# A change to a kernel

A Trainium2 kernel in Tile. Each change is traced through the code before it is run; then its result is given, and at the end why.

## The inputs

The reference program's inputs, by name, type and shape:

~~~text
x: float32 [4, 512, 256]
ctx_1024: float32 [4, 512, 256]
L0_attn_norm_w: float32 [2, 256]
L0_attn_in_proj_w: float32 [2, 1024, 256]
L0_attn_conv_w: float32 [2, 512, 4]
L0_attn_conv_b: float32 [2, 512]
L0_attn_x_proj_w: float32 [2, 48, 512]
L0_attn_dt_w: float32 [2, 512, 16]
L0_attn_dt_b: float32 [2, 512]
L0_attn_A_log: float32 [2, 512, 16]
L0_attn_Dp: float32 [2, 512]
L0_attn_out_w: float32 [2, 256, 512]
L0_xattn_Wq: float32 [256, 256]
L0_xattn_bq: float32 [256]
L0_xattn_Wk: float32 [256, 256]
L0_xattn_bk: float32 [256]
L0_xattn_Wv: float32 [256, 256]
L0_xattn_bv: float32 [256]
L0_xattn_Wo: float32 [256, 256]
L0_xattn_bo: float32 [256]
L0_ffn_Wg: float32 [256, 8]
L0_ffn_Wu: float32 [8, 256, 512]
L0_ffn_Wd: float32 [8, 512, 256]
L0_ffn_W1: float32 [256, 512]
L0_ffn_W2: float32 [512, 256]
~~~

## The kernel

This version passes the check below. Parts that the changes do not touch are left out, as marked.

~~~python
from contextlib import ExitStack
import numpy as np
import concourse.bass as bass
import concourse.tile as tile
from concourse import mybir
from concourse._compat import with_exitstack
from concourse.masks import make_identity
F32 = mybir.dt.float32
I32 = mybir.dt.int32
AF = mybir.ActivationFunctionType
ALU = mybir.AluOpType
AX = mybir.AxisListType
PSUM = bass.MemoryType.PSUM
P = 128
B, L, D = 4, 512, 256
KD = D // P
TB = L // P
NL = 2
EI = 512
NE = EI // P
NS = 16
RK = 16
DBC = RK + 2 * NS
KC = 4
# ... lines 25 to 27 left out
NH, HD = 16, 16
HS = 32
NG = NH * HS // P
QSCALE = 1.0 / float(np.sqrt(HD))
NX = 8
FF = 512
NF = FF // P
NTB = B * TB
TOP = 2
ROWS = B * L
NB = B * L * TOP // P + NX - 1
SPARE = NX
RW = D + 1
C_CW, C_CB, C_DTB, C_DP = 0, KC, KC + 1, KC + 2
NPC = KC + 3
# ... lines 43 to 48 stand in the diff
def decoder_layer(
    ctx: ExitStack,
    tc: tile.TileContext,
    x,
    ctxT,
    norm_w,
    in_wT,
    chan,
    a_log,
    xp_wT,
    dt_wT,
    out_wT,
# ... lines 61 to 74 left out
):
    nc = tc.nc
    const = ctx.enter_context(tc.tile_pool(name="const", bufs=1))
    small = ctx.enter_context(tc.tile_pool(name="small", bufs=4))
    xs = const.tile([P, B, TB, D], F32, name="xs")
    ident = const.tile([P, P], F32, name="ident")
    make_identity(nc, ident)
# ... lines 82 to 89 left out
    def layernorm(dst, src):
# ... lines 91 to 96 left out
        for t in range(TB):
            nc.vector.tensor_scalar(
                dst[:, t, :], src[:, t, :], mv[:, t, 0:1], rstd[:, t : t + 1], ALU.subtract, ALU.mult
            )
    def transposed(psum, dst, src, evacuate):
        for k in range(KD):
            pt = psum.tile([P, L], F32, tag="mm", name="pt")
            for t in range(TB):
                nc.tensor.transpose(pt[:, t * P : (t + 1) * P], src[:, t, k * P : (k + 1) * P], ident)
            evacuate(dst[:, k, :], pt, k)
    def by_halves(dst, pt, k):
        if k % 2 == 0:
            nc.scalar.copy(dst, pt)
        else:
            nc.vector.tensor_copy(dst, pt)
    kept = ctx.enter_context(tc.tile_pool(name="kept", bufs=1, space=bass.MemoryType.DRAM))
# ... lines 113 to 115 left out
    rows_in = kept.tile([NX * ROWS + SPARE * P, RW], F32, name="rows_in")
    rows_out = kept.tile([NB * P + TOP * B * L, D], F32, name="rows_out")
    def queries(b, bank, new, wqs, bqs):
        xn = new([P, TB, D], "xn")
# ... lines 120 to 128 left out
        nc.gpsimd.tensor_tensor(low, low, rstd, ALU.mult)
        yield True
        for t in range(TB):
            nc.scalar.activation(
                xn[:, t, :], xs[:, b, t, :], AF.Identity, bias=low[:, t : t + 1], scale=rstd[:, t : t + 1]
            )
        yield True
        xnT = new([P, KD, L], "xnT")
        for k in range(KD):
            pt = bank("pt")
            for t in range(TB):
                nc.tensor.transpose(pt[:, t * P : (t + 1) * P], xn[:, t, k * P : (k + 1) * P], ident)
            yield True
            nc.scalar.copy(xnT[:, k, :], pt)
            yield False
        qs = new([P, KD, L], "qs")
        for m in range(KD):
            pq = bank("pq")
            for k in range(KD):
                nc.tensor.matmul(
                    pq, wqs[:, k, m * P : (m + 1) * P], xnT[:, k, :], start=(k == 0), stop=(k == KD - 1)
                )
            yield True
            nc.scalar.activation(qs[:, m, :], pq, AF.Identity, bias=bqs[:, m : m + 1], scale=QSCALE)
            yield False
        nc.sync.dma_start(blocks(kept_q[b]), qs)
        yield False
    def chained(*steps):
        for s in steps:
            yield from s
    with ExitStack() as ph:
        hold = ph.enter_context(tc.tile_pool(name="ssm_hold", bufs=1))
        wp = ph.enter_context(tc.tile_pool(name="ssm_w", bufs=1))
        wp2 = ph.enter_context(tc.tile_pool(name="ssm_w2", bufs=2))
# ... lines 163 to 175 stand in the diff
        for q in range(NQ):
            rows = slice(q * QP, (q + 1) * QP)
            nc.vector.tensor_copy(joined[rows], ident[rows, rows])
        beta = ps_beta.tile([P, 2, L], F32, name="beta")
        nc.vector.memset(beta, BETA)
        nc.vector.memset(beta[:, :, 0:1], 0.0)
        decays = [hold.tile([P, 2, L], F32, name=f"decay{i}") for i in range(4)]
        for dA in decays:
            nc.vector.memset(dA[:, :, 0:1], 0.0)
# ... lines 185 to 198 stand in the diff
            nc.sync.dma_start(nw, norm_w[l].rearrange("(k p) -> p k", p=P), allow_slow_non_contiguous=True)
            inw = [None, None]
            inw[0] = wp.tile([P, KD, EI], F32, name="inw0")
            nc.sync.dma_start(inw[0], blocks(in_wT[l])[:, :, :EI])
            chn = wp.tile([P, NE, NPC], F32, name="chn")
            nc.sync.dma_start(chn, blocks(chan[l]))
            xpw = wp.tile([P, NE, DBC], F32, name="xpw")
            nc.sync.dma_start(xpw, blocks(xp_wT[l]))
            dtw = wp.tile([RK, EI], F32, name="dtw")
# ... lines 208 to 220 stand in the diff
                if l == 0:
                    nc.gpsimd.tensor_scalar(dst, ident, column, None, ALU.mult)
                else:
                    nc.scalar.activation(dst, ident, AF.Copy, scale=column)
            for e in range(NE):
                for k in range(KC):
                    scaled(taps[:, e, k, :], chn[:, e, C_CW + k : C_CW + k + 1])
                scaled(diagD[:, e, :], chn[:, e, C_DP : C_DP + 1])
        made = {}
        stored = set()
        def bank(name):
            return ps.tile([P, L], F32, tag="mm", name=name)
        def inner(l, half, xnT, m):
            pp = bank("pp")
            for k in range(KD):
                nc.tensor.matmul(
                    pp,
                    weights[l][1][half][:, k, m * P : (m + 1) * P],
                    xnT[:, k, :],
                    start=(k == 0),
                    stop=(k == KD - 1),
                )
            return pp
# ... lines 244 to 254 stand in the diff
                    st = small.tile([P, nc.vector.BN_STATS_DIM], F32, name="st")
                    nc.vector.bn_stats(st, xt[:, t, :])
                    nc.vector.bn_aggr(mv[:, t, :], st)
                low = small.tile([P, TB], F32, name="low")
                nc.vector.tensor_scalar_mul(low, mv[:, :, 0], -1.0)
                rstd = inv_sqrt(mv[:, :, 1])
                rms = small.tile([P, TB], F32, name="rms")
                nc.gpsimd.tensor_tensor(rms, rstd, rstd, ALU.mult)
                nc.gpsimd.tensor_tensor(rms, rms, mv[:, :, 1], ALU.mult)
                nc.gpsimd.tensor_scalar(rms, rms, EPS, None, ALU.add)
                nc.gpsimd.tensor_tensor(rms, rms, neghalf, ALU.pow)
                nc.gpsimd.tensor_tensor(low, low, rstd, ALU.mult)
                both = small.tile([P, TB, 2], F32, name="both")
                nc.gpsimd.tensor_tensor(both[:, :, 0], rstd, rms, ALU.mult)
                nc.gpsimd.tensor_tensor(both[:, :, 1], low, rms, ALU.mult)
# ... lines 270 to 272 left out
                xn = pre1.tile([P, TB, D], F32, tag="big", name="xn")
                for t in range(TB):
                    nc.scalar.activation(
                        xn[:, t, :], xt[:, t, :], AF.Identity, bias=both[:, t, 1:2], scale=both[:, t, 0:1]
                    )
                yield
                for _ in range(4 if b > 0 else 0):
                    yield
            else:
                if b == 0:
                    diagonals(l)
# ... lines 284 to 290 stand in the diff
                nc.vector.tensor_scalar_mul(ssq, ssq, 1.0 / D)
                rstd = inv_sqrt(ssq)
                yield
                for t in range(TB):
                    nc.scalar.activation(xn[:, t, :], cur[:, t, :], AF.Copy, scale=rstd[:, t : t + 1])
                yield
                yield
            xnT = pre1.tile([P, KD, L], F32, name="xnT")
            pts = []
            for k in range(KD):
                pts.append(bank("pt"))
                for t in range(TB):
                    nc.tensor.transpose(pts[k][:, t * P : (t + 1) * P], xn[:, t, k * P : (k + 1) * P], ident)
            yield
            for k in range(KD):
                nc.scalar.activation(xnT[:, k, :], pts[k], AF.Copy, scale=nw[:, k : k + 1])
            if l == 0:
                for t in range(TB):
# ... lines 309 to 315 stand in the diff
                    pps.append(inner(l, 0, xnT, 2 * i + j))
                    yield
                    nc.scalar.copy(xpads[j][:, PAD:], pps[j])
                pcs = []
                for j in range(2):
                    pcs.append(bank("pc"))
                    for k in range(KC):
                        nc.tensor.matmul(
                            pcs[j],
                            taps[:, 2 * i + j, k, :],
                            xpads[j][:, k : k + L],
                            start=(k == 0),
                            stop=(k == KC - 1),
# ... lines 329 to 362 stand in the diff
                big = pre1.tile([P, 2, L], F32, name="big")
                u = pre1.tile([P, 2, L], F32, name="u")
                for j in range(2):
                    bias = chn[:, 2 * i + j, C_DTB : C_DTB + 1]
                    nc.scalar.activation(u[:, j, :], pas[2 * i + j], AF.Abs, bias=bias)
                    nc.scalar.activation(big[:, j, :], pas[2 * i + j], AF.Relu, bias=bias)
# ... lines 369 to 374 stand in the diff
                ln = pre1.tile([P, 2, L], F32, name="ln")
                nc.scalar.activation(ln, w, AF.Ln)
                yield
                nc.scalar.activation(w, w, AF.Identity, bias=1.0, scale=-1.0)
                sums = []
                for j in range(2):
                    sums.append(bank("sum"))
                    terms = (w, u, ln, big)
                    for k, t in enumerate(terms):
# ... lines 384 to 403 stand in the diff
                pz = inner(l, 1, made[s][4], e)
                yield
# ... lines 406 to 412 stand in the diff
            wide = made[s][2]
            copies[i] = []
            for k, name in enumerate(("deltas", "dxs")):
                t = ring2.tile([P, 2, L], F32, name=name)
                src = wide[k, e * P + q * QP : e * P + (q + 2) * QP, :].rearrange("(a p) t -> p a t", a=2)
                for r in range(NQ):
# ... lines 419 to 441 stand in the diff
                beta.rearrange("p n t -> p (n t)"),
                entering.pop(u).rearrange("p n t -> p (n t)"),
                0.0,
# ... lines 445 to 454 stand in the diff
                ALU.add,
# ... lines 456 to 482 stand in the diff
            z = made[s][0]
            gated = z[e // 2][:, e % 2, :]
            nc.vector.tensor_tensor(gated, ys.pop((s, e)), gated, ALU.mult)
            if e < NE - 1:
                return
            made.pop(s)
# ... lines 489 to 497 stand in the diff
                for i in range(2):
                    for k in range(NE):
                        nc.tensor.matmul(
                            po[:, i, :],
                            z[k // 2][:, k % 2, (t + i) * P : (t + i + 1) * P],
                            outw[:, k, :],
                            start=(k == 0),
                            stop=(k == NE - 1),
                        )
                yield
                cur = xs[:, b, t : t + 2, :]
                nc.vector.tensor_tensor(cur, cur, po, ALU.add)
# ... lines 510 to 526 stand in the diff
            wqk = wp.tile([P, KD, EI], F32, name="inw0")
            nc.sync.dma_start(wqk[:, :, :D], blocks(wqT))
            nc.sync.dma_start(wqk[:, :, D:], blocks(wkT))
            bqs = wp.tile([P, KD], F32, name="nw")
            nc.sync.dma_start(bqs, bq)
            nc.scalar.mul(bqs, bqs, QSCALE)
            bks = small.tile([P, KD], F32, name="bks")
            nc.sync.dma_start(bks, bk)
            room = wp.tile([P, NE, KC, P], F32, name="taps").rearrange("p e k q -> p (e k q)")
            wv = room[:, : KD * D].rearrange("p (k d) -> p k d", k=KD)
            nc.sync.dma_start(wv, blocks(wvT))
            vs = room[:, 2 * D : 6 * D].rearrange("p (t d) -> p t d", t=TB)
            bvs = room[:1, 6 * D : 7 * D]
            nc.sync.dma_start(bvs, bv.unsqueeze(0))
            ones = room[:1, 7 * D : 7 * D + P]
            nc.vector.memset(ones, 1.0)
            where = {"xn": "big", "xnT": "u", "qs": "w"}
            for b in range(B):
                cT = pre1.tile([P, KD, L], F32, tag="ln", name="cT")
                nc.sync.dma_start(cT, blocks(ctxT[b]))
                if b < B - 1:
                    for later in queries(
                        b, bank, lambda shape, name: pre1.tile(shape, F32, tag=where[name], name=name), wqk, bqs
                    ):
                        if later:
# ... lines 552 to 554 left out
                ks = pre1.tile([P, KD, L], F32, tag="xnT", name="ks")
                for m in range(KD):
                    pk = bank("pk")
# ... lines 558 to 566 left out
                    nc.scalar.activation(ks[:, m, :], pk, AF.Identity, bias=bks[:, m : m + 1])
                nc.sync.dma_start(blocks(kept_k[b]), ks)
                for t in range(0, TB, 2):
                    pv = ps.tile([P, 2, D], F32, tag="mm", name="pv")
                    for i in range(2):
                        for k in range(KD):
                            nc.tensor.matmul(
                                pv[:, i, :],
                                cT[:, k, (t + i) * P : (t + i + 1) * P],
                                wv[:, k, :],
                                start=(k == 0),
                                stop=False,
                            )
                        nc.tensor.matmul(pv[:, i, :], ones, bvs, start=False, stop=True)
# ... lines 581 to 591 stand in the diff
                        next(background)
                    background = chained(background, prologue(*steps[1]))
                else:
                    for _ in background:
                        pass
# ... lines 597 to 627 stand in the diff
        finished(*pairs[-1][:2])
        for _ in projections.pop():
            pass
    route = ctx.enter_context(tc.tile_pool(name="route", bufs=1))
    route2 = ctx.enter_context(tc.tile_pool(name="route2", bufs=2))
    dram = ctx.enter_context(tc.tile_pool(name="tables", bufs=1, space=bass.MemoryType.DRAM))
    wgs = route.tile([P, KD, NX], F32, name="wgs")
    nc.sync.dma_start(wgs, blocks(wg))
    ties_to = route.tile([P, NX, NX], F32, name="ties_to")
    nc.gpsimd.memset(ties_to, 1.0)
    nc.gpsimd.affine_select(
# ... lines 639 to 643 left out
        pattern=[[1, NX], [-1, NX]],
# ... lines 645 to 658 left out
    region = route.tile([P, NX], F32, name="region")
    nc.gpsimd.iota(region, pattern=[[ROWS, NX]], base=1, channel_multiplier=0, allow_small_or_imprecise_dtypes=True)
    chain = route.tile([P, NX, TB], F32, name="chain")
# ... lines 662 to 679 left out
    def apart(sent, others):
        for o in others:
            tc.declare_no_dep(sent, o, reason="rows of their own")
        others.append(sent)
    def behind(reader, writers):
        for w in writers:
            tc.add_manual_dep(
# ... lines 687 to 689 left out
                reason="rows of any of them",
            )
    scatters = []
    xnTs = [route.tile([P, KD, L], F32, name=f"xnT{b}") for b in range(B)]
    sel = route.tile([P, B, TB, NX], F32, name="sel")
    rank = route.tile([P, B, TB, NX], F32, name="rank")
    place = route.tile([P, B, TB, NX], F32, name="place")
    portion = route.tile([P, B, TB, 2], F32, name="portion")
    counts = [route.tile([P, NX], F32, name=f"counts{b}") for b in range(B + 1)]
    nc.vector.memset(counts[0], 0.0)
    unit_row = route.tile([P, 1], F32, name="unit_row")
    nc.vector.tensor_reduce(
        unit_row, ident.rearrange("p (j r) -> p j r", r=HS)[:, :, HD : HD + 1].rearrange("p j o -> p o j"), AX.X, ALU.add
    )
    def routed(b, bank):
        one = [P, TB, NX]
        two = [P, TB, NX, NX]
        row = [route2.tile([P, TB, RW], F32, name=f"row{c}") for c in range(TOP)]
        xn = row[0][:, :, :D]
# ... lines 709 to 718 left out
        for t in range(TB):
            nc.vector.tensor_scalar(
                xn[:, t, :], xs[:, b, t, :], mv[:, t, 0:1], rstd[:, t : t + 1], ALU.subtract, ALU.mult
# ... lines 722 to 724 left out
        nc.gpsimd.tensor_copy(row[1][:, :, :D], xn)
        for k in range(KD):
            pt = bank("pt")
            for t in range(TB):
                nc.tensor.transpose(pt[:, t * P : (t + 1) * P], xn[:, t, k * P : (k + 1) * P], ident)
            yield True
            by_halves(xnTs[b][:, k, :], pt, k)
            yield False
        pg = bank("pg")
        for t in range(TB):
            for k in range(KD):
                nc.tensor.matmul(
                    pg[:, t * NX : (t + 1) * NX],
# ... lines 738 to 743 left out
        logits = pg[:, : TB * NX].rearrange("p (t e) -> p t e", e=NX)
# ... lines 745 to 747 left out
        nc.vector.tensor_tensor(prob, logits, stat.unsqueeze(2).to_broadcast(one), ALU.subtract)
        nc.scalar.activation(prob, prob, AF.Exp)
        yield False
        nc.vector.tensor_reduce(stat, prob, AX.X, ALU.add)
        nc.vector.reciprocal(stat, stat)
        nc.vector.tensor_tensor(prob, prob, stat.unsqueeze(2).to_broadcast(one), ALU.mult)
        theirs = prob.unsqueeze(2).to_broadcast(two)
        own = prob.unsqueeze(3).to_broadcast(two)
# ... lines 756 to 759 left out
        nc.vector.tensor_tensor(ties, ties, ties_to.unsqueeze(1).to_broadcast(two), ALU.mult)
        yield False
        nc.vector.tensor_tensor(ahead, theirs, own, ALU.is_gt)
        nc.vector.tensor_tensor(ahead, ahead, ties, ALU.add)
        yield False
        mine = sel[:, b]
        nc.vector.tensor_reduce(mine, ahead, AX.X, ALU.add)
        nc.vector.tensor_scalar(mine, mine, 1.5, None, ALU.is_lt)
        yield False
        pc = bank("pc")
        n = TB * NX
# ... lines 771 to 774 left out
        tot = small.tile([P, NX, TB], F32, name="tot")
        nc.vector.tensor_copy(tot, pc[:, n : 2 * n].rearrange("p (t e) -> p e t", e=NX))
        run = small.tile([P, NX, TB], F32, name="run")
        nc.vector.tensor_tensor_scan(
            run.rearrange("p e t -> p (e t)"),
# ... lines 780 to 782 left out
            ALU.mult,
            ALU.add,
        )
        nc.vector.tensor_tensor(counts[b + 1], counts[b], run[:, :, TB - 1], ALU.add)
        nc.vector.tensor_tensor(run, run, tot, ALU.subtract)
        nc.vector.tensor_tensor(run, run, counts[b].unsqueeze(2).to_broadcast([P, NX, TB]), ALU.add)
        nc.vector.tensor_tensor(
            rank[:, b],
            pc[:, :n].rearrange("p (t e) -> p t e", e=NX),
            run.rearrange("p e t -> p t e"),
            ALU.add,
# ... lines 794 to 796 left out
        nc.vector.tensor_tensor(here, rank[:, b], region.unsqueeze(1).to_broadcast(one), ALU.add)
        nc.vector.tensor_tensor(here, here, mine, ALU.mult)
        pl = small.tile([P, 2, TB], F32, name="pl")
        nc.vector.tensor_reduce(pl[:, 0], here, AX.X, ALU.max)
        nc.vector.tensor_reduce(pl[:, 1], here, AX.X, ALU.add)
        nc.vector.tensor_tensor(pl[:, 1], pl[:, 1], pl[:, 0], ALU.subtract)
        at = small.tile([P, 2, TB], I32, name="at")
        nc.vector.tensor_scalar(at, pl, 1.0, None, ALU.subtract)
        for c in range(TOP):
            for t in range(TB):
                sent = nc.gpsimd.indirect_dma_start(
                    rows_in,
# ... lines 809 to 811 left out
                    bounds_check=NX * ROWS - 1,
# ... lines 813 to 816 left out
        nc.vector.tensor_tensor(share, mine, prob, ALU.mult)
        nc.vector.tensor_reduce(stat, share, AX.X, ALU.add)
        nc.vector.reciprocal(stat, stat)
        nc.vector.tensor_tensor(share, share, stat.unsqueeze(2).to_broadcast(one), ALU.mult)
        hit = small.tile(one, F32, name="hit")
        for c in range(2):
            nc.vector.tensor_tensor(hit, here, pl[:, c].unsqueeze(2).to_broadcast(one), ALU.is_equal)
            nc.vector.tensor_tensor(hit, hit, share, ALU.mult)
            nc.vector.tensor_reduce(portion[:, b, :, c], hit, AX.X, ALU.add)
            yield False
    def together(*steps):
        steps = list(steps)
        while steps:
            for s in list(steps):
                if next(s, steps) is steps:
                    steps.remove(s)
    att_act = ctx.enter_context(tc.tile_pool(name="att_act", bufs=2))
    att_w = ctx.enter_context(tc.tile_pool(name="att_w", bufs=1))
    wo = att_w.tile([P, KD, D], F32, name="wo")
    nc.sync.dma_start(wo, blocks(woT))
    up = att_w.tile([P, KD, FF], F32, name="up")
    nc.sync.dma_start(up, blocks(w1))
    dn = att_w.tile([P, NF, D], F32, name="dn")
    nc.sync.dma_start(dn, blocks(w2))
    bos = att_w.tile([P, D], F32, name="bos")
    nc.sync.dma_start(bos, bo.partition_broadcast(P))
    def projected(b, un, bank, ts=range(TB)):
        for t in ts:
            tok = slice(t * P, (t + 1) * P)
            pn = bank("pn")
            for g in range(NG):
                nc.tensor.transpose(pn[:, g * P : (g + 1) * P], un[:, g, tok], ident)
# ... lines 849 to 852 left out
            on = att_act.tile([P, NH, HD], F32, name="on")
            nc.vector.tensor_tensor(on, heads[:, :, :HD], rec.unsqueeze(2).to_broadcast([P, NH, HD]), ALU.mult)
            flat = on.rearrange("p h d -> p (h d)")
            yield False
            pb = bank("pb")
            for k in range(KD):
                nc.tensor.transpose(pb[:, k * P : (k + 1) * P], flat[:, k * P : (k + 1) * P], ident)
            yield True
            oT = att_act.tile([P, KD, P], F32, name="oT")
            nc.scalar.copy(oT, pb[:, : KD * P].rearrange("p (k q) -> p k q", k=KD))
            yield False
            po = bank("po")
# ... lines 865 to 867 left out
            nc.vector.tensor_tensor(xs[:, b, t, :], xs[:, b, t, :], po[:, :D], ALU.add)
            yield False
    with ExitStack() as ph:
        wp = ph.enter_context(tc.tile_pool(name="att_hold", bufs=1))
        ring = ph.enter_context(tc.tile_pool(name="att_ring", bufs=2))
        exps = ph.enter_context(tc.tile_pool(name="att_exp", bufs=5))
        ps = ph.enter_context(tc.tile_pool(name="att_ps", bufs=3, space=PSUM))
        ps_o = ph.enter_context(tc.tile_pool(name="att_ps_o", bufs=1, space=PSUM))
        ph.enter_context(tc.manual_schedule())
        qpads, kpads, vpads, tops = [], [], [], []
        for i in range(2):
            q = wp.tile([P, NG, L], F32, name=f"qpad{i}")
            nc.gpsimd.memset(q, 0.0)
            qpads.append(q)
            k = wp.tile([P, NG, L], F32, name=f"kpad{i}")
            nc.vector.tensor_copy(
                k.rearrange("p g l -> p (g l)"), unit_row.to_broadcast([P, NG * L])
            )
            kpads.append(k)
        for i in range(2):
            t = wp.tile([P, TB, P], F32, name=f"tops{i}")
            nc.vector.memset(t, 0.0)
            tops.append(t)
            v = wp.tile([P, TB, NH, HS], F32, name=f"vpad{i}")
            nc.vector.memset(v, 0.0)
            nc.gpsimd.memset(v[:, :, :, HD : HD + 1], 1.0)
            vpads.append(v)
        wqs = wp.tile([P, KD, D], F32, name="wqs")
        nc.sync.dma_start(wqs, blocks(wqT))
        bqs = wp.tile([P, KD], F32, name="bqs")
        nc.sync.dma_start(bqs, bq)
        nc.scalar.mul(bqs, bqs, QSCALE)
        def fetched(b):
            k, q = kpads[b % 2], qpads[b % 2]
            for dst, src in ((k, kept_k[b]), (q, kept_q[b])):
                rows = src.rearrange("(g j r) t -> j r g t", j=P // HS, r=HD)
                for j in range(P // HS):
                    nc.sync.dma_start(dst[j * HS : j * HS + HD], rows[j])
            v = ring.tile([P, TB, NH, HD], F32, tag="wide", name="v")
            nc.sync.dma_start(v.rearrange("p t h d -> p t (h d)"), blocks(kept_v[b]))
# ... lines 908 to 911 left out
        def bank(name):
            return ps_o.tile([P, L], F32, tag="mm", name=name)
        LEAD = 10
        lowered = {}
        def flipped(u):
            b, g = divmod(u, NG)
            pt = bank("pt")
# ... lines 919 to 936 left out
        held = None
        between = queries(B - 1, bank, lambda shape, name: ring.tile(shape, F32, tag="wide", name=name), wqs, bqs)
        un, outs, at = {}, {}, {}
        n = B * NG * 8
        for s in range(-LEAD, n + 2):
# ... lines 942 to 944 left out
            if k == 2 and g == 0 and 0 <= b < B:
                un[b] = att_act.tile([P, NG, L], F32, name="un")
                if b > 0:
                    for _ in between:
                        held = None
                    between = chained(projected(b - 1, un[b - 1], bank), routed(b - 1, bank))
# ... lines 951 to 985 left out
                a = exps.tile([P, 2, L], F32, name="at")
# ... lines 987 to 1002 left out
        for _ in between:
            pass
    with ExitStack() as ph:
        hold = ph.enter_context(tc.tile_pool(name="ffn_hold", bufs=1))
        act2 = ph.enter_context(tc.tile_pool(name="ffn_act2", bufs=2))
        act3 = ph.enter_context(tc.tile_pool(name="ffn_act3", bufs=3))
        act6 = ph.enter_context(tc.tile_pool(name="ffn_act6", bufs=6))
        ps = ph.enter_context(tc.tile_pool(name="ffn_ps", bufs=2, space=PSUM))
# ... lines 1011 to 1016 left out
        def shared(b):
# ... lines 1018 to 1030 left out
            for t in range(TB):
# ... lines 1032 to 1040 left out
                xt = xs[:, b, t, :]
                nc.vector.tensor_tensor(xt, xt, pw[:, :D], ALU.add)
                yield
        def placed():
            wide = [P, NX, NTB]
# ... lines 1046 to 1073 left out
        def bank(name):
            return ps.tile([P, L], F32, tag=next(turns), name=name)
        together(projected(B - 1, un[B - 1], bank, (0, 2)), projected(B - 1, un[B - 1], bank, (1, 3)))
        two = [shared(0), shared(1)]
        for i, _ in enumerate(routed(B - 1, bank)):
# ... lines 1079 to 1083 left out
        got, turned, risen, flipped, targets, experts = {}, {}, {}, {}, {}, {}
# ... lines 1085 to 1095 left out
        def turn(i):
            xg = got.pop(i)
            pt = ps.tile([P, L], F32, tag="turn", name="pt")
# ... lines 1099 to 1102 left out
            turned[i] = act2.tile([P, D], F32, name="xgT")
# ... lines 1104 to 1157 left out
        def combined(b):
            for c in range(TOP):
                first = NB * P + (c * B + b) * L
# ... lines 1161 to 1164 left out
                for t in range(TB):
                    xt = xs[:, b, t, :]
# ... lines 1167 to 1212 left out
def kernel(**inputs):
# ... lines 1214 to 1217 left out
    for name, a in _arranged({k: np.asarray(v) for k, v in inputs.items()}).items():
        a = np.ascontiguousarray(a)
        arrays[f"in_{name}_dram"] = a
        args.append(nc.dram_tensor(f"in_{name}_dram", a.shape, mybir.dt.from_np(a.dtype), kind="ExternalInput").ap())
    args.append(nc.dram_tensor("out_0_dram", (B, L, D), F32, kind="ExternalOutput").ap())
# ... lines 1223 to 1226 left out
~~~

## The check

Each version is built for the chip and then run in the instruction-level simulator with its race detector on. The run must end, and the outputs must be finite and agree with the reference within bounds. A version can fail by a data race, a semaphore race, a deadlock, NaN or inf, wrong values, a read of memory that it has not written, or a refusal by the build. The simulator fills memory that was never written with NaN and refuses most reads of bytes that still belong to an earlier tile. Tile gives a tile its slot at its first write; tiles of one tag take their slots in the order in which the code first writes them, while other ready work may be reordered; a deadlock over slots is found when the kernel is built.

## Change 1, to the kernel above

~~~diff
--- before.py
+++ after.py
@@ -43,6 +43,12 @@
 NQ = 4
 QP = P // NQ
 SQ = NS // NQ
+CHUNKS = (0, 104, 206, 308, 410, L)
+NCH = len(CHUNKS) - 1
+CW = CHUNKS[1]
+CR = NQ + CHUNKS[2] - CHUNKS[1]
+FIRST = [max(0, c - NQ) for c in CHUNKS[:-1]]
+TURNS = ("ffhfh",) * 4 + ("fhfhf",) * 3 + ("hfhff",)
 def blocks(ap):
     return ap.rearrange("(c p) f -> p c f", p=P)
 @with_exitstack
@@ -163,13 +169,14 @@
         dram = ph.enter_context(tc.tile_pool(name="ssm_dram", bufs=2, space=bass.MemoryType.DRAM))
         pre1 = ph.enter_context(tc.tile_pool(name="ssm_pre1", bufs=1))
         pre2 = ph.enter_context(tc.tile_pool(name="ssm_pre2", bufs=2))
-        pre3 = ph.enter_context(tc.tile_pool(name="ssm_pre3", bufs=3))
-        pre4 = ph.enter_context(tc.tile_pool(name="ssm_pre4", bufs=4))
+        pre5 = ph.enter_context(tc.tile_pool(name="ssm_pre5", bufs=5))
         ring2 = ph.enter_context(tc.tile_pool(name="ssm_ring2", bufs=2))
+        ring4 = ph.enter_context(tc.tile_pool(name="ssm_ring4", bufs=4))
         ring3 = ph.enter_context(tc.tile_pool(name="ssm_ring3", bufs=3))
         ps_beta = ph.enter_context(tc.tile_pool(name="ssm_ps_beta", bufs=1, space=PSUM))
         ps_v = ph.enter_context(tc.tile_pool(name="ssm_ps_v", bufs=1, space=PSUM))
-        ps_y = ph.enter_context(tc.tile_pool(name="ssm_ps_y", bufs=2, space=PSUM))
+        ps_vf = ph.enter_context(tc.tile_pool(name="ssm_ps_vf", bufs=1, space=PSUM))
+        ps_y = ph.enter_context(tc.tile_pool(name="ssm_ps_y", bufs=1, space=PSUM))
         ps = ph.enter_context(tc.tile_pool(name="ssm_ps", bufs=2, space=PSUM))
         ph.enter_context(tc.manual_schedule())
         joined = hold.tile([P, QP], F32, name="joined")
@@ -185,14 +192,51 @@
         xpads = [hold.tile([P, PAD + L], F32, name=f"xpad{i}") for i in range(2)]
         for t in xpads:
             nc.vector.memset(t[:, 0:PAD], 0.0)
-        nothing = hold.tile([P, 2 * RW], F32, name="nothing")
+        nothing = hold.tile([P, RW], F32, name="nothing")
         nc.gpsimd.memset(nothing, 0.0)
         def emptied(r, step=8 * P):
             nc.sync.dma_start(
-                rows_in[r : r + step, :].rearrange("(p j c) d -> p j (c d)", p=P, c=2),
-                nothing.unsqueeze(1).to_broadcast([P, step // P // 2, 2 * RW]),
+                rows_in[r : r + step, :].rearrange("(p j) d -> p j d", p=P),
+                nothing.unsqueeze(1).to_broadcast([P, step // P, RW]),
             )
             return r + step
+        power = hold.tile([P, 2, CW], F32, name="power")
+        far = hold.tile([P, 2, NQ], F32, name="far")
+        carried = hold.tile([P, NQ, P], F32, name="carried")
+        nc.gpsimd.memset(carried, 0.0)
+        firsts = hold.tile([P, NCH, NQ], F32, name="firsts")
+        band = hold.tile([P, NCH, NQ, CW], F32, name="band")
+        def powers():
+            seed = pre1.tile([P, 2, L], F32, tag="w", name="seed")
+            nc.gpsimd.memset(seed, 0.0)
+            nc.gpsimd.tensor_copy(seed[:CR, 0, :CW], ident[:CR, :CW])
+            nc.gpsimd.tensor_copy(seed[:CR, 1, : CR - NQ], ident[:CR, NQ:CR])
+            nc.gpsimd.memset(seed[:NQ, 1, 0:1], 1.0)
+            run = pre1.tile([P, 2, L], F32, tag="ln", name="run")
+            nc.vector.tensor_tensor_scan(
+                run.rearrange("p n t -> p (n t)"),
+                beta.rearrange("p n t -> p (n t)"),
+                seed.rearrange("p n t -> p (n t)"),
+                0.0,
+                ALU.mult,
+                ALU.add,
+            )
+            nc.vector.tensor_copy(power, run[:, :, :CW])
+            step = CR - NQ
+            nc.vector.tensor_copy(far[:, 0], run[:, 0, CW :: step])
+            nc.vector.tensor_copy(far[:, 1], run[:, 1, step::step][:, :NQ])
+            nc.vector.memset(far[:NQ, 1], 0.0)
+        def banded():
+            for c in range(NCH):
+                w = CHUNKS[c + 1] - CHUNKS[c]
+                wide = [CR, NQ, w]
+                nc.gpsimd.tensor_tensor(
+                    band[:CR, c, :, :w],
+                    power[:CR, min(c, 1), :w].unsqueeze(1).to_broadcast(wide),
+                    firsts[:CR, c, :].unsqueeze(2).to_broadcast(wide),
+                    ALU.mult,
+                )
+                yield
         weights = {}
         def load_weights(l):
             nw = wp.tile([P, KD], F32, name="nw")
@@ -208,13 +252,11 @@
             nc.sync.dma_start(dtw, dt_wT[l])
             negA = wp2.tile([P, NE, NQ, SQ], F32, name="negA")
             nc.sync.dma_start(negA, a_log[l])
-            outw = wp2.tile([P, NE, D], F32, name="outw")
-            nc.sync.dma_start(outw, blocks(out_wT[l]))
             nc.scalar.activation(negA, negA, AF.Exp)
             nc.vector.tensor_scalar_mul(negA, negA, -1.0)
             taps = wp.tile([P, NE, KC, P], F32, name="taps")
             diagD = wp2.tile([P, NE, P], F32, name="diagD")
-            weights[l] = nw, inw, chn, xpw, dtw, outw, negA, taps, diagD
+            weights[l] = nw, inw, chn, xpw, dtw, [], negA, taps, diagD
         def diagonals(l):
             chn, taps, diagD = weights[l][2], *weights[l][7:]
             def scaled(dst, column):
@@ -244,11 +286,11 @@
         def prologue(l, b):
             cur = xs[:, b]
             if l == 0:
-                xt = pre1.tile([P, TB, D], F32, tag="xn", name="xt")
+                xt = pre1.tile([P, TB, D], F32, tag="u", name="xt")
                 nc.sync.dma_start(xt, blocks(x[b]))
             if b == 0:
                 load_weights(l)
-            nw, inw, chn, xpw, dtw, outw, negA, taps, diagD = weights[l]
+            nw, inw, chn, xpw, dtw, _, negA, taps, diagD = weights[l]
             if l == 0:
                 mv = small.tile([P, TB, 2], F32, name="mv")
                 for t in range(TB):
@@ -284,7 +326,7 @@
                 yield
                 yield
                 ssq = small.tile([P, TB], F32, name="ssq")
-                xn = pre1.tile([P, TB, D], F32, tag="xn", name="xn")
+                xn = pre1.tile([P, TB, D], F32, tag="big", name="xn")
                 for t in range(TB):
                     nc.scalar.activation(xn[:, t, :], cur[:, t, :], AF.Square, accum_out=ssq[:, t : t + 1])
                 yield
@@ -309,7 +351,7 @@
                     nc.scalar.activation(
                         cur[:, t, :], xt[:, t, :], AF.Identity, bias=low[:, t : t + 1], scale=rstd[:, t : t + 1]
                     )
-            xb = [pre3.tile([P, 2, L], F32, name="xb") for _ in range(2)]
+            xb = []
             for i in range(2):
                 pps = []
                 for j in range(2):
@@ -329,34 +371,47 @@
                         )
                     yield
                     e = 2 * i + j
-                    nc.scalar.activation(xb[i][:, j, :], pcs[j], AF.Silu, bias=chn[:, e, C_CB : C_CB + 1])
+                    xb.append(pre5.tile([P, L], F32, name="xb"))
+                    nc.scalar.activation(xb[e], pcs[j], AF.Silu, bias=chn[:, e, C_CB : C_CB + 1])
             pd = bank("pd")
             for e in range(NE):
                 nc.tensor.matmul(
-                    pd[:DBC, :], xpw[:, e, :], xb[e // 2][:, e % 2, :], start=(e == 0), stop=(e == NE - 1)
+                    pd[:DBC, :], xpw[:, e, :], xb[e], start=(e == 0), stop=(e == NE - 1)
                 )
             yield
-            dbc = pre2.tile([DBC, L], F32, name="dbc")
+            dbc = pre1.tile([DBC, L], F32, name="dbc")
             nc.scalar.copy(dbc, pd[:DBC, :])
             rows = dram.tile([DBC, L], F32, name="rows")
             nc.sync.dma_start(rows, dbc)
             bc = []
             for name, first in (("Bs", RK), ("Cs", RK + NS)):
-                t = pre2.tile([P, SQ, L], F32, name=name)
+                n0 = 1 if name == "Bs" else 0
+                t = pre2.tile([P, SQ - n0, L], F32, name=name)
                 for q in range(NQ):
                     r = first + q * SQ
                     nc.sync.dma_start(
-                        t[q * QP : (q + 1) * QP], rows[r : r + SQ, :].partition_broadcast(QP)
+                        t[q * QP : (q + 1) * QP], rows[r + n0 : r + SQ, :].partition_broadcast(QP)
                     )
                 bc.append(t)
             wide = dram.tile([2, EI, L], F32, name="wide")
-            made[l, b] = [None, xb, wide, bc, xnT]
+            turned = []
+            made[l, b] = [None, xb, wide, bc, xnT, turned]
             pas = {}
             def steps_of(i):
                 for j in range(2):
                     e = 2 * i + j
                     pas[e] = bank("pa")
                     nc.tensor.matmul(pas[e], dtw[:, e * P : (e + 1) * P], dbc[:RK, :], start=True, stop=True)
+            pb = bank("pb")
+            for c in range(NCH):
+                nc.tensor.transpose(
+                    pb[:CR, c * 64 : c * 64 + DBC], dbc[:, FIRST[c] : FIRST[c] + CR], ident[:DBC, :DBC]
+                )
+            yield
+            nc.scalar.copy(
+                firsts[:CR], pb[:CR, : NCH * 64].rearrange("p (c r) -> p c r", r=64)[:, :, RK : RK + NS : SQ]
+            )
+            nc.scalar.copy(firsts[:NQ, 1:, :], ident[:NQ, :NQ].unsqueeze(1).to_broadcast([NQ, NCH - 1, NQ]))
             steps_of(0)
             yield
             for i in range(2):
@@ -369,6 +424,16 @@
                     if j == 0:
                         yield
                 nc.scalar.activation(u, u, AF.Exp, scale=-1.0)
+                if i == 0:
+                    ways = carried.rearrange("p c (d q) -> p c d q", q=QP)
+                    for c in range(NCH - 1):
+                        shape = [CR, NCH - 1 - c, NQ]
+                        nc.gpsimd.tensor_tensor(
+                            ways[:CR, c, c:, :NQ],
+                            far[:CR, min(c, 1), : NCH - 1 - c].unsqueeze(2).to_broadcast(shape),
+                            firsts[:CR, c, :].unsqueeze(1).to_broadcast(shape),
+                            ALU.mult,
+                        )
                 yield
                 w = pre1.tile([P, 2, L], F32, name="w")
                 nc.scalar.activation(w, u, AF.Identity, bias=1.0)
@@ -384,20 +449,50 @@
                         nc.tensor.matmul(sums[j], ident, t[:, j, :], start=(k == 0), stop=(k == len(terms) - 1))
                 yield
                 for j in range(2):
-                    nc.vector.tensor_tensor(w[:, j, :], sums[j], xb[i][:, j, :], ALU.mult)
+                    nc.vector.tensor_tensor(w[:, j, :], sums[j], xb[2 * i + j], ALU.mult)
                     nc.scalar.copy(ln[:, j, :], sums[j])
-                if i == 0:
-                    steps_of(1)
                 for k, t in enumerate((ln, w)):
                     nc.sync.dma_start(blocks(wide[k, 2 * i * P : (2 * i + 2) * P, :]), t)
                 stored.update(((l, b), e, q) for e in (2 * i, 2 * i + 1) for q in (0, 2))
+                yield
+                dxT = pre2.tile([P, NCH, 2 * P], F32, name="dxT")
+                made[l, b][5].append(dxT)
+                pts = []
+                for c in range(NCH - 1):
+                    if c % 2 == 0:
+                        pts.append(bank("pt"))
+                    for j in range(2):
+                        o = (c % 2 * 2 + j) * P
+                        nc.tensor.transpose(pts[-1][:CR, o : o + P], w[:, j, FIRST[c] : FIRST[c] + CR], ident)
+                yield
+                for c, pt in enumerate(pts):
+                    nc.scalar.copy(dxT[:CR, 2 * c : 2 * c + 2, :].rearrange("p c m -> p (c m)"), pt[:CR, :])
+                c = NCH - 1
+                pt = bank("pt")
+                for j in range(2):
+                    nc.tensor.transpose(pt[:CR, j * P : (j + 1) * P], w[:, j, FIRST[c] : FIRST[c] + CR], ident)
+                yield
+                nc.scalar.copy(dxT[:CR, c, :], pt[:CR, : 2 * P])
+                for c in range(NCH - 1):
+                    k = CW if c == 0 else CR
+                    nc.tensor.matmul(
+                        pt[:, 2 * P :], carried[:k, c, :], dxT[:k, c, :], start=(c == 0), stop=(c == NCH - 2)
+                    )
+                yield
+                for c in range(1, NCH):
+                    nc.scalar.copy(dxT[:NQ, c, :], pt[(c - 1) * QP : (c - 1) * QP + NQ, 2 * P :])
+                ready.add(((l, b), i))
                 if i == 0:
+                    steps_of(1)
                     yield
         def gates(s):
             l, b = s
-            z = [pre3.tile([P, 2, L], F32, name="z") for _ in range(2)]
+            z = [pre2.tile([P, 2, L], F32, name="z") for _ in range(2)]
             made[s][0] = z
             if b == 0:
+                outw = wp.tile([P, NE, D], F32, name="outw")
+                nc.sync.dma_start(outw, blocks(out_wT[l]))
+                weights[l][5].append(outw)
                 weights[l][1][1] = wp.tile([P, KD, EI], F32, name="inw1")
                 nc.sync.dma_start(weights[l][1][1], blocks(in_wT[l])[:, :, EI:])
             for e in range(NE):
@@ -406,7 +501,14 @@
                 nc.scalar.activation(z[e // 2][:, e % 2, :], pz, AF.Silu)
         steps = [(l, b) for l in range(NL) for b in range(B)]
         pairs = [(s, e, q) for s in steps for e in range(NE) for q in (0, 2)]
-        units = [(i, n) for i in range(len(pairs)) for n in range(SQ)]
+        units = []
+        for i in range(len(pairs)):
+            ns, js = iter(range(1, SQ)), iter(((0,), (1,)))
+            units += [(i, next(ns), (0, 1)) if c == "f" else (i, 0, next(js)) for c in TURNS[i % len(TURNS)]]
+        per = len(TURNS[0])
+        groups = [u for u, (i, n, js) in enumerate(units) if 0 in js]
+        wholes = [u for u in groups if units[u][1] > 0]
+        closing = {(i, j): u for u, (i, n, js) in enumerate(units) for j in js}
         copies = {}
         def copied(i):
             s, e, q = pairs[i]
@@ -419,23 +521,49 @@
                     nc.sync.dma_start(t[r * QP : (r + 1) * QP], src)
                 copies[i].append(t)
         entering = {}
+        decaying = {}
         def decayed(u):
-            i, n = units[u]
+            i, n, js = units[u]
             s, e, q = pairs[i]
-            dA = decays[u % len(decays)]
+            dA = decays[groups.index(u) % len(decays)]
+            decaying[i, n] = dA
             for j in range(2):
                 nc.scalar.activation(
                     dA[:, j, 1:], copies[i][0][:, j, 1:], AF.Exp, scale=weights[s[0]][6][:, e, q + j, n : n + 1]
                 )
         def driven(u):
-            i, n = units[u]
+            i, n, js = units[u]
             Bs = made[pairs[i][0]][3][0]
             m = ring3.tile([P, 2, L], F32, name="m")
-            nc.gpsimd.tensor_tensor(m, copies[i][1], Bs[:, n, :].unsqueeze(1).to_broadcast([P, 2, L]), ALU.mult)
+            nc.gpsimd.tensor_tensor(m, copies[i][1], Bs[:, n - 1, :].unsqueeze(1).to_broadcast([P, 2, L]), ALU.mult)
             entering[u] = m
         ys = {}
         projections = []
+        filtering = {}
+        def filtered(u):
+            i, n, (j,) = units[u]
+            s, e, q = pairs[i]
+            v = ps_vf.tile([P, L], F32, name="vf")
+            first = e % 2 * P + (q + j) * QP
+            for c in range(NCH):
+                k = CW if c == 0 else CR
+                for r in range(NQ):
+                    nc.tensor.matmul(
+                        v[r * QP : (r + 1) * QP, CHUNKS[c] : CHUNKS[c + 1]],
+                        made[s][5][e // 2][:k, c, first : first + QP],
+                        band[:k, c, r, : CHUNKS[c + 1] - CHUNKS[c]],
+                        start=True,
+                        stop=True,
+                    )
+            filtering[u] = v
         def scanned(u):
+            i, n, js = units[u]
+            dA = decaying[i, n][:, js[0] : js[-1] + 1, :]
+            if n == 0:
+                v = filtering.pop(u)
+                h = ring2.tile([P, L], F32, name="hh")
+                nc.vector.tensor_tensor_scan(h, dA[:, 0, :], v, 0.0, ALU.mult, ALU.add)
+                return h.unsqueeze(1)
             v = ps_v.tile([P, 2, L], F32, name="v")
             nc.vector.tensor_tensor_scan(
                 v.rearrange("p n t -> p (n t)"),
@@ -445,10 +573,10 @@
                 ALU.mult,
                 ALU.add,
             )
-            h = ring2.tile([P, 2, L], F32, name="h")
+            h = ring4.tile([P, 2, L], F32, name="h")
             nc.vector.tensor_tensor_scan(
                 h.rearrange("p n t -> p (n t)"),
-                decays[u % len(decays)].rearrange("p n t -> p (n t)"),
+                dA.rearrange("p n t -> p (n t)"),
                 v.rearrange("p n t -> p (n t)"),
                 0.0,
                 ALU.mult,
@@ -456,27 +584,26 @@
             )
             return h
         def weighted(u, h):
-            i, n = units[u]
+            i, n, js = units[u]
             Cs = made[pairs[i][0]][3][1]
-            hc = ring3.tile([P, 2, L], F32, name="hc")
-            nc.gpsimd.tensor_tensor(hc, h, Cs[:, n, :].unsqueeze(1).to_broadcast([P, 2, L]), ALU.mult)
-            return hc
+            nc.gpsimd.tensor_tensor(h, h, Cs[:, n, :].unsqueeze(1).to_broadcast([P, len(js), L]), ALU.mult)
+            return h
         def summed(u, hc):
-            i, n = units[u]
+            i, n, js = units[u]
             s, e, q = pairs[i]
             if (s, e) not in ys:
                 ys[s, e] = ps_y.tile([P, L], F32, name="y")
                 xb = made[s][1]
                 nc.tensor.matmul(
-                    ys[s, e], weights[s[0]][8][:, e, :], xb[e // 2][:, e % 2, :], start=True, stop=False
+                    ys[s, e], weights[s[0]][8][:, e, :], xb[e], start=True, stop=False
                 )
-            for j in range(2):
+            for k, j in enumerate(js):
                 nc.tensor.matmul(
                     ys[s, e][(q + j) * QP : (q + j + 1) * QP, :],
                     joined,
-                    hc[:, j, :],
+                    hc[:, k, :],
                     start=False,
-                    stop=(n == SQ - 1),
+                    stop=(u == closing[i, j]),
                 )
         def finished(s, e):
             l, b = s
@@ -489,9 +616,9 @@
             projections.append(projected(s, z))
         def projected(s, z):
             l, b = s
-            outw = weights[l][5]
+            outw = weights[l][5][0]
             if l == NL - 1:
-                xt = pre1.tile([P, TB, D], F32, tag="xn", name="xt")
+                xt = pre1.tile([P, TB, D], F32, tag="w", name="xt")
                 nc.sync.dma_start(xt, blocks(x[b]))
             for t in range(0, TB, 2):
                 po = ps.tile([P, 2, D], F32, tag="mm", name="po")
@@ -510,17 +637,22 @@
                 if l == NL - 1:
                     nc.gpsimd.tensor_tensor(cur, cur, xt[:, t : t + 2, :], ALU.add)
             yield
+        ready = set()
+        AHEAD = 2
+        LEAD = 3
         background = prologue(*steps[0])
+        next(background)
+        powers()
         while pairs[1] not in stored:
             next(background)
-        AHEAD = 2
-        LEAD = 3
         copied(0)
         copied(1)
-        for u in range(LEAD):
+        for u in groups[:LEAD]:
             decayed(u)
-        for u in range(AHEAD):
+        for u in wholes[:AHEAD]:
             driven(u)
+        for _ in banded():
+            pass
         before = None
         empty = 0
         def kept_from():
@@ -581,11 +713,11 @@
                     yield
                     nc.scalar.copy(vs[:, t : t + 2, :], pv)
                 nc.sync.dma_start(blocks(kept_v[b]), vs)
-        for u, (i, n) in enumerate(units):
+        for u, (i, n, js) in enumerate(units):
             s, e, q = pairs[i]
-            if u % 13 == 12 and empty < NX * ROWS + SPARE * P:
+            if u % 16 == 15 and empty < NX * ROWS + SPARE * P:
                 empty = emptied(empty)
-            if n == 0 and (e, q) == (0, 0):
+            if u % per == 0 and (e, q) == (0, 0):
                 k = steps.index(s)
                 if k == 0:
                     for _ in range(2):
@@ -597,31 +729,45 @@
                     background = prologue(*steps[k + 1]) if k + 1 < len(steps) else kept_from()
                 foreground = gates(s)
                 slot = 0
-            if u + LEAD < len(units):
-                i2, n2 = units[u + LEAD]
-                if n2 == 0 and i2 + 1 < len(pairs):
+            if u in groups and groups.index(u) + LEAD < len(groups):
+                later = groups[groups.index(u) + LEAD]
+                i2 = units[later][0]
+                if later % per == 0 and i2 + 1 < len(pairs):
                     while pairs[i2 + 1] not in stored:
                         next(background)
                     copied(i2 + 1)
-                decayed(u + LEAD)
-            if u + AHEAD < len(units):
-                driven(u + AHEAD)
+                decayed(later)
+            if n > 0 and wholes.index(u) + AHEAD < len(wholes):
+                driven(wholes[wholes.index(u) + AHEAD])
+            if u % per == 1 and q == 0 and u > per:
+                finished(*pairs[i - 1][:2])
             h = scanned(u)
-            if n == 1 and q == 0 and u > SQ:
-                finished(*pairs[i - 1][:2])
-            if projections:
-                if next(projections[0], s) is s:
-                    projections.pop()
-            elif slot > 1 and foreground is not None:
-                if next(foreground, s) is s:
-                    foreground = None
-            if slot > 0 and (slot <= 6 or foreground is None):
-                next(background, None)
-            slot += 1
+            if n > 0:
+                if projections:
+                    if next(projections[0], s) is s:
+                        projections.pop()
+                elif slot > 1 and foreground is not None:
+                    if next(foreground, s) is s:
+                        foreground = None
+                if slot > 0 and (slot <= 6 or foreground is None):
+                    next(background, None)
+                    if slot > 6:
+                        next(background, None)
             hc = weighted(u, h)
+            if u + 2 < len(units) and units[u + 2][1] == 0:
+                s2, e2 = pairs[units[u + 2][0]][:2]
+                while (s2, e2 // 2) not in ready:
+                    next(background)
+                filtered(u + 2)
             if before is not None:
                 summed(*before)
             before = u, hc
+            if slot == 36 and k + 1 < len(steps):
+                bands = banded()
+            if slot >= 36 and k + 1 < len(steps):
+                for _ in range(2):
+                    next(bands, None)
+            slot += 1
         for _ in background:
             pass
         summed(*before)
~~~

### Trace

1. Hunks in order.
 - Constants: CHUNKS (0, 104, 206, 308, 410, 512), NCH 5, CW 104, CR 106, FIRST (0, 100, 202, 304, 406), TURNS.
 - Pools: pre3 and pre4 go; pre5, ring4 and ps_vf come; ps_y drops to 1.
 - `nothing` halves; new tiles `power`, `far`, `carried`, `firsts`, `band`; `powers()` and `banded()`.
 - `outw` moves into `gates` under wp; `xn`/`xt` take tags u, big, w.
 - `xb` becomes four single tiles; `Bs` loses state 0; dbc is transposed into `firsts`; `carried`, `dxT`, `ready` are added.
 - `units` become 5 per pair ("f" whole, "h" half with n = 0); `decays` is indexed by `groups`.
 - `filtered` and a new `scanned` branch; `weighted` works in place; `summed` uses `closing`.
 - Main loop reordered; bands rebuilt from slot 36.

2. PSUM. beta is 4 KiB (2 banks), v 2, vf 1, y 1, mm 2: eight banks, exactly the size the Trainium skill's PSUM page gives. That fits.

3. SBUF. Growth: band 8320, dxT 10240, power 832, carried 2048, far 32, firsts 80, in all 21552 bytes. Savings: xb 2048, z 4096, pre1's xn 4096, dbc 2048, Bs 4096, nothing 1028, outw 4096, in all 21508. h/hh/hc is 20480 both ways. Net about +44 bytes; the total cannot be formed from printed lines, and the growth is small.

4. `powers()` shapes. `run[:, 0, CW :: step]` takes 104, 206, 308, 410: four. `step::step` takes 102, 204, 306, 408, 510, cut to four. `far` holds NQ = 4. `seed` is zeroed before its copies, and `beta` was memset. Both inputs of the scan are one PSUM and one SBUF operand, so the rule of one PSUM tensor input holds. Nothing unwritten is read.

5. `firsts`, `carried`, `dxT`. The last transpose reads `dbc[:, 406:512]`, inside L. pb uses 5 * 64 = 320 columns of 512. `firsts[:CR]` is written before `banded` reads `[:CR]`. `carried` is memset whole, then rows up to 106 are filled. `dxT[:CR, c]` is written for all five c; rows 0 to 3 of c ≥ 1 are replaced from `pt[(c-1)*32 ...]`. The carried matmul reuses the bank of `pt`, but the columns `2 * P:` are disjoint and the transposes accumulate nothing, so its `start` clearing bits costs nothing.

6. Does vf with one buffer block? For "ffhfh", filtered(2) is issued at u=0 and filtered(4) at u=2, after `h = scanned(u)` of u=2 has popped and read vf. For "hfhff", 35 at u=33 and 37 at u=35, again after the scan. It rotates cleanly. Every matmul in it starts and stops its own disjoint block.

7. Does y with one buffer block? The closing unit of pair 1 is u=9, summed in iteration 10. `finished` runs at u=11 before `scanned`; summed(10), the first writer of the next y, comes at the end of iteration 11. The old y's last reader is issued first.

8. z and outw with fewer buffers. In step 1 the projection takes slots 1, 3, 5, 6 (three yields and the end); gates runs at 8, 10, 11, 13, 15. z[0] half 0 is written at slot 10, and `finished(s, 0)` reads it at slot 11. The old z and outw are last read by slot 6. Good.

9. xb with five slots. The next step's xb[1], [2], [3] reuse old xb[0], [1], [2], read at slots 1, 11, 21. Counting visible prologue yields, xb[1] is written near slot 20, xb[2] and xb[3] near 24. dxT: the old second tile is last read by filtered(37), issued at u=35; the new one is written at about slot 39. band is rebuilt from slot 36, after that same read. Some prologue lines are left out, but extra yields would only delay these writes.

10. mm banks at k=0, slot 6: `sums` takes two banks while the foreground's third pz awaits its Silu at slot 8. PE waits for that Silu. ACT's earlier work up to slot 8 depends on scans, and scan 8 needs no PE output issued after the blocked matmul; h's slot for u=8 was last read by summed(1). No cycle appears.

11. `decays`. The unchanged line `decays = [hold.tile(...) for i in range(4)]` gives four fixed tiles, and `dA = decays[groups.index(u) % len(decays)]` picks one. `groups` holds the units with 0 in js. For pair 0, "ffhfh": units 0 and 1 whole, 2 is n=0 j=0, 3 whole, 4 is n=0 j=1. Group indices: unit 0→0, 1→1, 2→2, 3→3, 5→4, 6→5, 7→6, 8→7. Unit 4 has none; it reuses `decaying[0, 0]`, which is decays[2], half 1.
 How long must decays[2] live? Until scanned(4). What is written meanwhile?
 - u=0: decayed of index 3 (unit 3) into decays[3].
 - u=1: index 4 (unit 5) into decays[0], whose scan 0 is issued.
 - u=2: index 5 (unit 6) into decays[1], whose scan 1 is issued.
 - u=3: index 3 + LEAD 3 = 6 (unit 7) into decays[6 % 4 = 2].
 - u=4: scanned(4) reads `decaying[0, 0][:, 1:2, :]`, that is decays[2] half 1.
 At u=3, `decayed(later)` rewrites both halves, columns 1 on, with the decay of pair 1, n=0. It stands in the code before scanned(4), so tracked dependencies make scanned(4) wait for that write and read the newer bytes. The value is pair 1's decay, not pair 0's.

12. Could a pattern escape? "fhfhf" has h0 at position 1, a whole at 2, h1 at 3; "hfhff" has h0, whole, h1. In each, exactly one whole group stands between the halves, and at that group index g+1 the tile g+4 ≡ g (mod 4) is written. Middle trip, pair 3: unit 17 has index 14, decays[2]. At u=18 index 18 is written, unit 23 in "fhfhf" (20→16, 21→17, 22→18). So index 18 is unit 22, not 23: a whole unit with n=2. Thus even the state index is wrong there. Only the last pair escapes, having nothing later to load: 63 of 64 pairs use a wrong decay in their second half.

13. Is the error visible? The copies differ (`q * QP` against `(q + 2) * QP` or another e), so delta belongs to other channels, and the A of pair 3's victim belongs to another state. It touches n=0 in all four quarters, four of 16 states, for half the channels, in both layers. Decays remain at most 1, so values stay finite. The result then drives top-2 routing, which can flip experts. Such an error should exceed any reasonable bound.

14. Race or refusal instead? The overwrite is an ordered write before an ordered read through tracked tiles, and the bytes are the same live `hold` tile, so neither the race detector nor the stale-read check has a cause to fire. `emptied` needs 17 calls; u % 16 == 15 gives 20 over 320 units.

15. Weighing: banks, new shapes and the traced rotations close; the four-tile decay ring with a lead of three does not, certain on every schedule. The forecast is finite but wrong outputs.

Verdict before the run: it gives wrong values (chance of passing: 5 in 100).

### Result

The version deadlocked.

~~~text
DeadlockException: Deadlock detected!
Tile pp_654 (needed by I-655, InstMatmult from kernel.py::278) is waiting for a slot of tag 'mm' of pool 'ssm_ps' (bufs=2); all of that tag's slots are held by sum_604, sum_609.
If the tiles on a line above must be live at the same time, raise bufs= for their tag or give some of them another tag.
  line 1369, in kernel: with tile.TileContext(nc) as tc:
~~~

## Trying a fix

The build says `pp_654` waits for an `mm` bank while `sum_604` and `sum_609` hold both. Step 10 stopped at slot 8, too early. The new `if n > 0` moves step 0's `gates` calls to slots 3, 5, 6, 8, 10. At slot 6 `background` issues both sums. Slot 8 issues the third Silu and the fourth `pp`, but `slot <= 6` keeps `background` out. At slot 10 that `pp`'s Silu precedes `nc.scalar.copy(ln[:, j, :], sums[j])` on ScalarE: Silu waits for `pp`, `pp` for the sums, their copies for Silu. A repair must evacuate the sums in slot 8; raising the limit there does so without more banks. The decay overwrite of steps 11 and 12 is mended too: `LEAD` 2 spares the shared tile until its second half.

~~~diff
--- before.py
+++ after.py
@@ -640,5 +640,5 @@
         ready = set()
         AHEAD = 2
-        LEAD = 3
+        LEAD = 2
         background = prologue(*steps[0])
         next(background)
@@ -750,7 +750,7 @@
                     if next(foreground, s) is s:
                         foreground = None
-                if slot > 0 and (slot <= 6 or foreground is None):
+                if slot > 0 and (slot <= 8 or foreground is None):
                     next(background, None)
-                    if slot > 6:
+                    if slot > 8:
                         next(background, None)
             hc = weighted(u, h)
~~~

At slot 8 the sums' evacuation now stands ahead of the fourth Silu, so both banks come free. Later steps make five background calls before `gates` ends, one more than before; the layer 1 prologue has six yields before its banks and `xnT`. With `LEAD` 2, group g+1 writes index g+3, never g's tile. No space is added. Left-out yields, the SBUF total and untested filter arithmetic remain risks, yet a pass is more likely than not. Chance of passing: 73 in 100.

The patched version passed the check.

The pass bears out the slot 8 call as the cure, since `LEAD = 2` alone leaves the order of the sums, the fourth `pp`, its Silu and the copies as it was; no chip ran it. "A repair must evacuate the sums in slot 8" is too strong: finishing step 0's gates before the sums would do too. Given up are the pause of `background` at slot 8 and a decay lead of three groups. Neither hunk was tested alone, so the run does not prove that `LEAD = 2` is needed.

## Why change 1 failed

The rule comes from the two-slot tag and from `tc.manual_schedule()`, under which each engine issues in the order written: while both banks are held, one of them must have no reader standing, on its own engine, behind an instruction that waits for a further tile of that tag. Before the change the calls did not depend on `n`, so in step 0 the gates' five calls fell in slots 2 to 6, while `slot <= 6` still let the background run; neither was parked with both banks held.

On a chip. The build stops while the instructions are being ordered, so no program exists and nothing reaches a chip.

The trace in hindsight. Step 10 went wrong. It saw `sums` take both banks while "the foreground's third pz awaits its Silu at slot 8", followed that one wait, and wrote "No cycle appears." It did not ask what the foreground emits next while the background is parked. Listing the `mm` writers and readers for u=6 to u=10 would have shown it. Step 15 therefore wrongly counted the banks among what closes and forecast wrong values: a build failure comes before any value.

Steps 11 to 13 named a second fault that recounts correctly: at u=3 `decayed(later)` rewrites decays[2] before scanned(4) reads it. No run shows its effect on the outputs. The patched version does not have it: with `LEAD = 2`, u=3 writes group index 5 into decays[1], and decays[2] is next written at u=5, after that scan.

To carry over. When two interleaved generators share a tag, list at each pause which tiles still await readers. Where these hold every slot, check that the other generator does not write a further tile of the tag and place its consumer ahead of those readers on the same engine, especially where a condition parks one generator.
